# A change to a kernel

A Trainium2 kernel in raw Bass. Each change is traced through the code before it is run; then its result is given, and at the end why.

## The inputs

From the reference program:

~~~python
kernel_name = 'mk_adj_preln_d1_adj_256_ce24c2'
_drawn_inputs = setup_inputs
def setup_inputs(seed: int = 0):
    np.random.seed(seed)
    _w = jnp.asarray
    def _rec_inputs():
        import jax
        import jax.numpy as jnp
        _gk = jax.random.key(seed)
        x = -0.000929 + 1 * jax.random.normal(jax.random.fold_in(_gk, 1), (8192, 256), jnp.float32)
        _a = jax.random.bernoulli(jax.random.fold_in(_gk, 2), 0.000488281, (8192, 8192))
        adj = _a.astype(jnp.int32)
        return x, adj
    x, adj = _rec_inputs()
    def _L0_gnn_setup():
        import jax, jax.numpy as jnp
        import numpy as np
        N, IN_F, H, D = (4096, 256, 4, 64)
        NEG_SLOPE = 0.2
        key = jax.random.key(seed)
        ks = jax.random.split(key, 8)
        s_w = 1.0 / np.sqrt(H * D)
        s_u = 1.0
        return {'inputs': jax.random.normal(ks[0], (N, IN_F), jnp.float32), 'adj_mat': jax.random.randint(ks[1], (N, N), 0, 2, jnp.int32), 'weight': jax.random.normal(ks[2], (IN_F, H * D), jnp.float32) * s_w, 'weight_u': jax.random.normal(ks[3], (H, D, 1), jnp.float32) * s_u, 'weight_v': jax.random.normal(ks[4], (H, D, 1), jnp.float32) * s_u, 'bias': jax.random.normal(ks[5], (1, H * D), jnp.float32) * s_w, 'proj_w': jax.random.normal(ks[6], (H * D, IN_F), jnp.float32) * (1.0 / np.sqrt(IN_F)), 'proj_b': jax.random.normal(ks[7], (H * D,), jnp.float32) * (1.0 / np.sqrt(IN_F))}
    _L0_gnn_all = _L0_gnn_setup()
    _L0_gnn_in = {k: v for k, v in _L0_gnn_all.items() if k in ('weight', 'weight_u', 'weight_v', 'bias', 'proj_w', 'proj_b', )}
    del _L0_gnn_all
    return {
        "x": x,
        "adj": adj,
        "L0_gnn_weight": _L0_gnn_in["weight"],
        "L0_gnn_weight_u": _L0_gnn_in["weight_u"],
        "L0_gnn_weight_v": _L0_gnn_in["weight_v"],
        "L0_gnn_bias": _L0_gnn_in["bias"],
        "L0_gnn_proj_w": _L0_gnn_in["proj_w"],
        "L0_gnn_proj_b": _L0_gnn_in["proj_b"],
    }
def setup_inputs(seed=0):
    import zlib
    import numpy as np
    out = dict(_drawn_inputs(seed))
    spreads = {}
    factors = {}
    for name, (base, spread) in spreads.items():
        noise = np.random.default_rng([zlib.crc32(name.encode()), seed]).standard_normal(out[name].shape)
        drawn = base * np.exp(spread * noise) if base else spread * noise
        out[name] = jnp.asarray(drawn.astype(out[name].dtype))
    for name, factor in factors.items():
        out[name] = (out[name] * factor).astype(out[name].dtype)
    return out
~~~

## The kernel

This version passes the check below. Parts that the changes do not touch are left out, as marked.

~~~python
from contextlib import ExitStack
import concourse.bass as bass
from concourse import mybir
ALU = mybir.AluOpType
ACT = mybir.ActivationFunctionType
F32 = mybir.dt.float32
BF16 = mybir.dt.bfloat16
I32 = mybir.dt.int32
U32 = mybir.dt.uint32
AX_X = mybir.AxisListType.X
P = 128
SLOTS = 16
OWN = 5
SPILL = SLOTS - OWN
BLOCKS = OWN + 1
BITS = 8
LOAD = 4
UNITS = 2
HELD = 4
GS = 2
RING = 3
FIRST = 16
LAST = 16383
NEG = -1e30
SLOPE = 0.2
EPS = 1e-5
class Steps:
    def __init__(self, sem):
        self.sem, self.n = sem, 0
    def __call__(self, ins):
        ins.then_inc(self.sem, 1)
        self.n += 1
        return self.n
def gat_kernel(nc, x, adj, weight, weight_u, weight_v, bias, proj_wT, proj_b, out):
    N, D = x.shape
    H, HD = weight_u.shape[0], weight_u.shape[1]
    HF = H * HD
    KC = D // P
    TILES = N // P
    WORDS = N // BITS
    UT = BITS // UNITS
    BANKS = WORDS // 512
    CANDS = 64
    SEG = WORDS // (CANDS // 8)
    ROW = HF + H
    LOADS = TILES // LOAD
    assert 2 * N - 1 == LAST and LOADS == FIRST
    groups = [(t, GS) for t in range(0, TILES, GS)]
    G = len(groups)
    LATE = G - 2
    counts = [2, 1] * (G // 2 - 2) + [2] * 3
    counts += [0] * (G + 2 - len(counts))
    assert sum(counts) == TILES - FIRST and counts[LATE] == GS and counts[LATE + 1] == 0
    picks = [list(range(FIRST + sum(counts[:g]), FIRST + sum(counts[:g + 1]))) for g in range(G + 2)]
    for g in range(1, G - 1):
        assert FIRST + sum(counts[:g]) >= groups[g][0] + groups[g][1]
    AHEAD = [g for g in range(1, LATE) if FIRST + sum(counts[:g - 1]) >= groups[g][0] + GS]
    gathers = [sum(BLOCKS * groups[q][1] for q in range(g % RING, g + 1, RING)) for g in range(G)]
    R_OFF, R_ROW, R_F2, R_F1 = SLOTS, SLOTS + 1, SLOTS + 2, SLOTS + 2 + H
    REC = R_F1 + H
    SENT = R_F1 - OWN
    E_OFF, E_ROW, E_F2 = R_OFF - OWN, R_ROW - OWN, R_F2 - OWN
    with ExitStack() as ctx:
        def sb(name, shape, dt=F32):
            return ctx.enter_context(nc.sbuf_tensor(name, shape, dt))
        def ps(name, shape):
            return ctx.enter_context(nc.psum_tensor(name, shape, F32))
        def sem(name):
            return ctx.enter_context(nc.semaphore(name))
        table = nc.dram_tensor("support_table", (N, ROW), F32, kind="Internal").ap()
        adj_raw = sb("adj_raw", [P, HELD, UT, WORDS], I32)
        base = sb("base", [P, TILES, HF])
# ... lines 73 to 75 left out
        WIDE = RING * GS * BLOCKS * ROW
        att = sb("att", [P, WIDE])
        gathered = att[:, :].rearrange("p (r b k c) -> p r b k c", r=RING, b=GS, k=BLOCKS)
        XN = 2 * LOAD * D
        x_in = att[:, 0:XN].rearrange("p (b i d) -> p b i d", b=2, i=LOAD)
        xhat = att[:, XN:2 * XN].rearrange("p (b i d) -> p b i d", b=2, i=LOAD)
        SN = 2 * 2 * LOAD * ROW
        stage = att[:, 2 * XN:2 * XN + SN].rearrange("p (b h i c) -> p b h i c", b=2, h=2, i=LOAD)
        assert 2 * XN + SN <= WIDE
        uv_tmp = base[:, TILES - 4:].rearrange("p (q c) d -> p q c d", q=2)
        uv_row = base[:, TILES - 6:TILES - 4]
# ... lines 87 to 91 left out
        before = sb("before", [P, P], BF16)
# ... lines 93 to 119 left out
        held = sb("held", [P, GS, SPILL])
        slot_pen = sb("slot_pen", [P, RING, GS, SPILL])
        mid = sb("mid", [P, GS])
        reach = sb("reach", [P, GS])
        distance = sb("distance", [P, GS, P])
        onehot = sb("onehot", [P, 2, GS, P])
        hT = onehot[:].rearrange("p a b m -> p a (b m)")
        onehotT = sb("onehotT", [P, RING, GS, P])
        edge_rec = sb("edge_rec", [P, 2, GS, SENT])
        edge_slot = sb("edge_slot", [P, GS])
        slot_hot = sb("slot_hot", [P, 2, GS, SPILL])
        slot_nbr = sb("slot_nbr", [P, GS, SPILL])
        edge_nbr = sb("edge_nbr", [P, GS])
        idx = sb("idx", [P, RING, GS, BLOCKS], U32)
        score = sb("score", [P, GS, BLOCKS, H])
        void = sb("void", [P, GS, BLOCKS, H])
# ... lines 136 to 156 left out
        def buffer_of(t):
            return 0 if t <= FIRST else (t - FIRST) % 2
# ... lines 159 to 179 left out
        s_idx_own = sem("own_indices_ready")
# ... lines 181 to 188 left out
        s_cleared = sem("ring_slot_cleared")
# ... lines 190 to 250 left out
        POOL_CONSTS = 18
        W_LOADS = 2 * KC + 4
        block = ctx.enter_context(nc.Block())
        @block.sync
        def _(sp):
            def load_x(g):
                if g >= 2:
                    sp.wait_ge(s_xhat, LOAD * (g - 1))
                    sp.wait_ge(s_basev, LOAD * (g - 1))
                sp.dma_start(x_in[:, g % 2].rearrange("p i d -> p (i d)"), x_v[g]).then_inc(s_x_in[g % 2], 16)
            def load_adj(t):
                for u in range(UNITS):
                    n = UNITS * t + u
                    if n >= HELD:
                        sp.wait_ge(s_adj_used, n - HELD + 1)
                    sp.dma_start(adj_raw[:, n % HELD].rearrange("p s e -> p (s e)"),
                                 adj_v[t // LOAD, t % LOAD, u]).then_inc(s_adj_in[n % HELD], 16)
            load_x(0)
            for dst, src in ((uv_row[:, 0, :], weight_u.rearrange("h d o -> o (h d)")),
                             (uv_row[:, 1, :], weight_v.rearrange("h d o -> o (h d)")),
                             (bias_row[:, :], bias),
                             (projb_row, proj_b.rearrange("(o d) -> o d", o=1))):
                sp.dma_start(dst, src.to_broadcast([P, HF])).then_inc(s_w_in, 16)
            for c in range(KC):
                sp.dma_start(w_all[:, c, 0, 0:HF], proj_wT[c * P:(c + 1) * P, :]).then_inc(s_w_in, 16)
                sp.dma_start(w_all[:, c, 1, 0:HF], weight[c * P:(c + 1) * P, :]).then_inc(s_w_in, 16)
            load_adj(0)
            load_x(1)
            load_adj(1)
            for g in range(2, LOADS):
                load_adj(g)
                load_x(g)
            for t in range(LOADS, TILES):
                load_adj(t)
            for g in range(LOADS - 1):
                sp.wait_ge(s_out, LOAD * (g + 1))
                sp.dma_start(out_v[g], base[:, LOAD * g:LOAD * (g + 1)].rearrange("p i d -> p (i d)")).then_inc(s_stored, 16)
            for t in range(TILES - LOAD, TILES):
                sp.wait_ge(s_out, t + 1)
                sp.dma_start(out_rows[t // LOAD, t % LOAD], base[:, t]).then_inc(s_stored, 16)
            sp.wait_ge(s_stored, 16 * (LOADS - 1 + LOAD))
            sp.wait_ge(s_flag, 1)
            with sp.If(sp.value_load(flag[0:1, 0:1], min_val=0, max_val=1) > 0):
                with sp.Fori(0, LOADS) as gi:
                    for qi in range(LOAD):
                        i = LOAD * gi + qi
                        sp.wait_ge(d_init, i + 1)
                        sp.dma_start(dn_x, x_rows[gi, qi]).then_inc(d_x_in, 16)
                        sp.dma_start(dn_adj, adj_rows[gi, qi]).then_inc(d_adj_in, 16)
                        with sp.Fori(0, LOADS) as gc:
                            for qc in range(LOAD):
                                c = LOAD * gc + qc
                                sp.wait_ge(d_acc, TILES * i + c + i + 1)
                                sp.dma_start(dn_sup, table_rows[gc, qc]).then_inc(d_sup_in, 16)
                        sp.wait_ge(d_out, i + 1)
                        sp.dma_start(out_rows[gi, qi], dn_out).then_inc(d_stored, 16)
                sp.wait_ge(d_stored, 16 * TILES)
        @block.tensor
        def _(pe):
            def transposes(t):
                pe.wait_ge(s_xhat, t + 1)
                if t >= 2:
                    pe.wait_ge(s_hT, t - 1)
                for c in range(KC):
                    mm = nc.tensor.transpose(ps_t[t % 2][:, c * P:(c + 1) * P],
                                             xhat[:, t // LOAD % 2, t % LOAD, c * P:(c + 1) * P], ident[:])
                mm.then_inc(s_xT, 1)
            def project(t):
                pe.wait_ge(s_hT, t + 1)
                if t >= 2:
                    pe.wait_ge(s_staged, t - 1)
                for half in range(2):
                    for c in range(KC):
                        mm = nc.tensor.matmul(ps_proj[t % 2][:, half, 0:ROW], hT[:, t % 2, c * P:(c + 1) * P],
                                              w_all[:, c, half, :], start=(c == 0), stop=(c == KC - 1))
                mm.then_inc(s_proj, 1)
            def pack_places(t):
                if buffer_of(t) == 1 and t == FIRST + 1:
                    pe.wait_ge(s_staged, TILES)
                elif t > 0:
                    pe.wait_ge(s_words_seen, t if t <= FIRST else t - 1)
                for k in range(BANKS):
                    nc.tensor.matmul(ps_words[buffer_of(t)][:, k * 512:(k + 1) * 512], ones_row[:],
                                     place[:, k * 512:(k + 1) * 512], start=True, stop=False)
            def pack_unit(t, u):
                n = UNITS * t + u
                pe.wait_ge(s_adj_in[n % HELD], 16 * (n // HELD + 1))
                for s in range(UT):
                    for k in range(BANKS):
                        mm = nc.tensor.matmul(ps_words[buffer_of(t)][:, k * 512:(k + 1) * 512],
                                              pack_w[:, u * UT + s, :], adj_low[:, n % HELD, s, k * 512:(k + 1) * 512],
                                              start=False, stop=(u == UNITS - 1 and s == UT - 1))
                mm.then_inc(s_adj_used, 1)
            pe.wait_ge(s_pool_const, POOL_CONSTS)
            pe.wait_ge(s_dve_const, 9)
            pack_places(0)
            for u in range(UNITS):
                pack_unit(0, u)
            pe.wait_ge(s_w_in, 16 * W_LOADS)
            pe.wait_ge(s_uv, 2 * KC)
            for g in range(LOADS):
                for q in range(LOAD + 1):
# ... lines 353 to 356 left out
                    if q == 1:
                        pack_places(g + 1)
                    if q > 0 and q % (LOAD // UNITS) == 0:
                        pack_unit(g + 1, q // (LOAD // UNITS) - 1)
            def offsets(g):
                first, size = groups[g]
                pe.wait_ge(s_spilled, g + 1)
                if g > 0:
                    pe.wait_ge(s_rec_sb, g)
                nc.tensor.matmul(ps_list[:, 0:size], before[:], spilled[:, first:first + size], start=True, stop=True)
                nc.tensor.matmul(ps_list[:, GS:GS + size], minus_mid[:], spilled[:, first:first + size],
                                 start=True, stop=True).then_inc(s_offset, 1)
            def edge_records(g):
                first, size = groups[g]
                pe.wait_ge(s_onehot, g + 1)
                pe.wait_ge(s_filed, g + 1)
                for b in range(size):
                    mm = nc.tensor.matmul(ps_rec[:, b], onehot[:, g % 2, b], record[:, first + b, OWN:R_F1],
                                          start=True, stop=True)
                mm.then_inc(s_rec, 1)
            def row_scores(g):
                pe.wait_ge(s_score, g + 1)
                for b in range(groups[g][1]):
                    mm = nc.tensor.matmul(ps_row[:, b].rearrange("p k h -> p (k h)"), onehotT[:, g % RING, b],
                                          score_slot[:, b].rearrange("p k h -> p (k h)"), start=True, stop=True)
                mm.then_inc(s_row, 1)
            def edge_refs(g):
                pe.wait_ge(s_ref, g + 1)
                for b in range(groups[g][1]):
                    mm = nc.tensor.matmul(ps_ref[:, b], onehot[:, g % 2, b], row_ref[:, b], start=True, stop=True)
                mm.then_inc(s_refe, 1)
            def aggregate(g, b):
                if g > 0:
                    last, n = groups[g - 1]
                    pe.wait_ge(s_out, last + min(b, n - 1) + 1)
                pe.wait_ge(s_weighted, groups[g][0] + b + 1)
                for k in range(BLOCKS):
                    mm = nc.tensor.matmul(ps_agg[:, b, 0:ROW], ident[:] if k < OWN else onehotT[:, g % RING, b],
                                          gathered[:, g % RING, b, k], start=(k == 0), stop=(k == BLOCKS - 1))
                mm.then_inc(s_agg, 1)
            pe.wait_ge(s_staged, TILES)
            pack_places(FIRST + 1)
            for u in range(UNITS):
                pack_unit(FIRST + 1, u)
            for g in range(LATE):
                if g not in AHEAD:
                    offsets(g)
                if g in AHEAD:
                    edge_records(g)
                if g >= 2:
                    aggregate(g - 2, 0)
                if g not in AHEAD:
                    edge_records(g)
                if g > 0:
                    row_scores(g - 1)
                if g >= 2:
                    aggregate(g - 2, 1)
                if g > 0:
                    edge_refs(g - 1)
                if g + 1 in AHEAD:
                    offsets(g + 1)
                for t in picks[g]:
                    if t + 2 < TILES - 1:
                        pack_places(t + 2)
                        for u in range(UNITS):
                            pack_unit(t + 2, u)
            offsets(LATE)
            pack_places(TILES - 1)
            for u in range(UNITS // 2):
                pack_unit(TILES - 1, u)
            aggregate(LATE - 2, 0)
            edge_records(LATE)
            row_scores(LATE - 1)
            aggregate(LATE - 2, 1)
            for u in range(UNITS // 2, UNITS - 1):
                pack_unit(TILES - 1, u)
            edge_refs(LATE - 1)
            pack_unit(TILES - 1, UNITS - 1)
            offsets(LATE + 1)
            aggregate(LATE - 1, 0)
            edge_records(LATE + 1)
            row_scores(LATE)
            aggregate(LATE - 1, 1)
            edge_refs(LATE)
            aggregate(LATE, 0)
            row_scores(LATE + 1)
            edge_refs(LATE + 1)
            aggregate(LATE, 1)
            aggregate(LATE + 1, 0)
            pe.wait_ge(s_check, 1)
            nc.tensor.matmul(ps_list[0:1, 0:1], missed[:, 2:3], ones_f[:], start=True, stop=True)
            nc.tensor.matmul(ps_list[0:1, 64:64 + TILES], ones_b[:], spilled[:], start=True,
                             stop=True).then_inc(s_missed, 1)
            aggregate(LATE + 1, 1)
            pe.wait_ge(s_flag, 1)
            with pe.If(pe.value_load(flag[0:1, 0:1], min_val=0, max_val=1) > 0):
                def spread_f1(n):
                    pe.wait_ge(d_diag, n + 1)
                    nc.tensor.matmul(ps_f1, dn_ones, dn_diag, start=True, stop=True).then_inc(d_f1, 1)
                with pe.Fori(0, TILES) as i:
                    pe.wait_ge(d_base, 6 * i + 4)
                    for c in range(KC):
                        mm = nc.tensor.transpose(ps_list[:, c * P:(c + 1) * P], dn_xhat[:, c * P:(c + 1) * P], ident[:])
                    mm.then_inc(d_xT, 1)
                    pe.wait_ge(d_hT, i + 1)
                    for c in range(KC):
                        mm = nc.tensor.matmul(ps_agg[:, 1, 0:HF], hT[:, 0, c * P:(c + 1) * P], w_all[:, c, 0, 0:HF],
                                              start=(c == 0), stop=(c == KC - 1))
                    mm.then_inc(d_proj, 1)
# ... lines 466 to 480 left out
        def _(act):
            step = Steps(s_act)
            def deviation(g):
                act.wait_ge(s_stats, g + 1)
                nc.scalar.activation(std[:], mean_var[:, :, 1], ACT.Sqrt, bias=eps_col[:, 0:1]).then_inc(s_std, 1)
            def transposed(t):
                act.wait_ge(s_xT, t + 1)
                if t >= 2:
                    act.wait_ge(s_proj, t - 1)
                nc.scalar.activation(hT[:, t % 2, :], ps_t[t % 2][:, 0:KC * P], ACT.Relu).then_inc(s_hT, 1)
            def staged(t):
                act.wait_ge(s_proj, t + 1)
                nc.scalar.activation(stage[:, t // LOAD % 2, :, t % LOAD, :], ps_proj[t % 2][:, :, 0:ROW],
                                     ACT.Copy).then_inc(s_staged, 1)
            act.wait_ge(s_dve_const, 9)
            deviation(0)
            for g in range(LOADS):
                for q in range(LOAD + 1):
                    if q < LOAD:
                        transposed(LOAD * g + q)
                    if q == 1 and g >= 2:
                        act.wait_ge(s_based, LOAD * (g - 1))
                        act.wait_ge(s_rows_out[g % 2], 16 * (g // 2))
                    if q > 0:
                        staged(LOAD * g + q - 1)
                    if q == 2 and g + 1 < LOADS:
                        deviation(g + 1)
                act.wait_ge(s_staged, LOAD * (g + 1))
                act.dma_start(table_v[g], stage[:, g % 2, 1].rearrange("p i c -> p (i c)")).then_inc(s_rows_out[g % 2], 16)
            def clear(g, at=0, size=GS):
                if g >= RING:
                    act.wait_ge(s_agg, groups[g - RING][0] + at + size)
                nc.scalar.activation(gathered[:, g % RING, at:at + size, :, HF:],
                                     row_no[:, 0:size * BLOCKS * H].rearrange("p (b k h) -> p b k h", b=size, k=BLOCKS),
                                     ACT.Copy, scale=0.0, bias=NEG).then_inc(s_cleared, 1)
            def distances(g):
                first, size = groups[g]
                act.wait_ge(s_spilled, g + 1)
                if g > 0:
                    act.wait_ge(s_onehot, g)
                nc.scalar.activation(reach[:, 0:size], spilled[:, first:first + size], ACT.Square, scale=0.5)
                nc.scalar.activation(slot_pen[:, g % RING, 0:size], held[:, 0:size], ACT.Copy, scale=-NEG,
                                     bias=NEG).then_inc(s_slot_pen, 1)
                act.wait_ge(s_offset, g + 1)
                n = step(nc.scalar.activation(mid[:, 0:size], ps_list[:, GS:GS + size], ACT.Copy))
                nc.scalar.activation(record[:, first:first + size, R_OFF], ps_list[:, 0:size],
                                     ACT.Copy).then_inc(s_filed, 1)
                act.wait_ge(s_act, n)
                for b in range(size):
                    last = nc.scalar.activation(distance[:, b], edge_odd[:], ACT.Square, scale=0.5,
                                                bias=mid[:, b:b + 1])
                last.then_inc(s_distance, 1)
            def record_edges(g):
                size = groups[g][1]
                act.wait_ge(s_rec, g + 1)
                if g >= 2:
                    act.wait_ge(s_score, g - 1)
                nc.scalar.activation(edge_rec[:, g % 2, 0:size], ps_rec[:, 0:size], ACT.Copy).then_inc(s_rec_sb, 1)
            def exponential(g):
                size = groups[g][1]
                act.wait_ge(s_shifted, g + 1)
                for b in range(size):
                    last = nc.scalar.activation(gathered[:, g % RING, b, :, HF:], shifted[:, b], ACT.Exp)
                last.then_inc(s_exp, 1)
            distances(0)
            for g in range(LATE):
                record_edges(g)
                if g == 0:
                    for b in range(2):
                        act.wait_ge(s_rows_out[b], 16 * (LOADS // 2))
                    act.wait_ge(s_xhat, TILES)
                    act.wait_ge(s_xT, TILES)
                    act.wait_ge(s_based, TILES)
                    for q in range(RING):
                        clear(q)
                if g > 0 and g + 1 not in AHEAD:
                    exponential(g - 1)
                if g + 1 >= RING:
                    clear(g + 1)
                distances(g + 1)
                if g > 0 and g + 1 in AHEAD:
                    exponential(g - 1)
            clear(LATE + 1, 0, 1)
            record_edges(LATE)
            exponential(LATE - 1)
            clear(LATE + 1, 1, 1)
            distances(LATE + 1)
            record_edges(LATE + 1)
            exponential(LATE)
            exponential(LATE + 1)
            act.wait_ge(s_flag, 1)
            with act.If(act.value_load(flag[0:1, 0:1], min_val=0, max_val=1) > 0):
                with act.Fori(0, TILES) as i:
                    act.wait_ge(d_base, 6 * i + 2)
                    nc.scalar.activation(std[:, 0:1], mean_var[:, 0, 1:2], ACT.Sqrt,
                                         bias=eps_col[:, 0:1]).then_inc(d_std, 1)
                    act.wait_ge(d_xT, i + 1)
# ... lines 578 to 585 left out
        def _(pool):
# ... lines 587 to 610 left out
            const(pool.tensor_tensor(bias_row[:], bias_row[:], projb_row, ALU.add))
            assert const.n == POOL_CONSTS
            pool.wait_ge(s_pool_const, POOL_CONSTS)
            for t in range(TILES):
                g, q = t // LOAD, t % LOAD
                if q == 0:
                    pool.wait_ge(s_x_in[g % 2], 16 * (g // 2 + 1))
                pool.tensor_tensor(base[:, t], x_in[:, g % 2, q, :], bias_row[:], ALU.add).then_inc(s_basev, 1)
                pool.wait_ge(s_staged, t + 1)
                pool.tensor_copy(record[:, t, R_F2:].rearrange("p (a h) -> p a h", a=2), stage[:, g % 2, :, q, HF:])
                pool.wait_ge(s_basev, t + 1)
                pool.tensor_tensor(base[:, t], base[:, t], stage[:, g % 2, 0, q, 0:HF], ALU.add).then_inc(s_based, 1)
            for b in range(2):
                pool.wait_ge(s_rows_out[b], 16 * (LOADS // 2))
            def gather(g, b, k):
                pool.indirect_dma_start(gathered[:, g % RING, b, k, :], None, table,
                                        bass.IndirectOffsetOnAxis(idx[:, g % RING, b, k:k + 1], 0),
                                        bounds_check=N - 1, oob_is_err=False).then_inc(s_gather[g % RING], 16)
            def gather_own(g):
                pool.wait_ge(s_idx_own, g + 1)
                pool.wait_ge(s_cleared, g + 1)
                for b in range(groups[g][1]):
                    for k in range(OWN):
                        gather(g, b, k)
            def gather_spill(g):
                pool.wait_ge(s_idx_spill, g + 1)
                for b in range(groups[g][1]):
                    gather(g, b, OWN)
            for g in range(G - 1):
                gather_own(g)
                gather_spill(g)
            for b in range(GS):
                pool.wait_ge(s_idx_own, G + b)
                pool.wait_ge(s_cleared, G + b)
                for k in range(OWN):
                    gather(G - 1, b, k)
            gather_spill(G - 1)
        @block.vector
        def _(dve):
            v = nc.vector
            step = Steps(s_dve)
            const = Steps(s_dve_const)
            def after(n):
                dve.wait_ge(s_dve, n)
            const(v.memset(eps_col[:], EPS))
            const(v.memset(ones_f[:], 1.0))
            const(v.memset(ones_b[:], 1.0))
            const(v.memset(ones_row[:], 1.0))
            const(v.memset(bit_one[:], 1))
            const(v.memset(seg_top[:], 0.0))
            dve.wait_ge(s_pool_const, 11)
# ... lines 662 to 679 left out
            const(v.tensor_copy(missed[:, 3:4], ones_f[:]))
            assert const.n == 9
            def pick_words(t, at):
                ps = ps_words[buffer_of(t)]
                dve.wait_ge(s_adj_used, UNITS * (t + 1))
                for s in range(CANDS // 8):
                    last = v.max(cand[:, s * 8:(s + 1) * 8], ps[:, s * SEG:(s + 1) * SEG])
                last.then_inc(s_words_seen, 1)
                dve.wait_ge(s_words_seen, t + 1)
                v.tensor_tensor(seg_top[:], seg_top[:], cand[:, 7::8], ALU.max)
                after(step(v.max(words[:, at, 0:8], cand[:])))
                after(step(v.match_replace(cand_rest[:], words[:, at, 0:8], cand[:], 0.0)))
                return step(v.max(words[:, at, 8:16], cand_rest[:]))
            def split_words(first, size, n):
                k = size * SLOTS
                after(n)
                after(step(v.tensor_copy(words_i[:, 0:k], words[:, 0:size].rearrange("p b k -> p (b k)"))))
                wide = words_i[:, 0:k].unsqueeze(2).to_broadcast([P, k, BITS])
                v.tensor_tensor(marks[:, 0:k], wide, bit_mask[:].unsqueeze(1).to_broadcast([P, k, BITS]),
                                ALU.bitwise_and)
                after(step(v.scalar_tensor_tensor(codes_i[:, 0:k], wide, WORDS - 1,
                                                  bit_code[:].unsqueeze(1).to_broadcast([P, k, BITS]),
                                                  ALU.bitwise_and, ALU.bitwise_xor)))
                after(step(v.scalar_tensor_tensor(codes[:, 0:size].rearrange("p b e -> p (b e)"),
                                                  marks[:, 0:k].rearrange("p k b -> p (k b)"), 0.0,
                                                  codes_i[:, 0:k].rearrange("p k b -> p (k b)"), ALU.is_gt, ALU.mult)))
                for b in range(size):
                    t = first + b
                    after(step(v.max(record[:, t, 0:8], codes[:, b])))
                    after(step(v.match_replace(codes_rest[:], record[:, t, 0:8], codes[:, b], 0.0)))
                    n = step(v.max(record[:, t, 8:16], codes_rest[:]))
                return n
            for g in range(LOADS):
                dve.wait_ge(s_x_in[g % 2], 16 * (g // 2 + 1))
# ... lines 714 to 729 left out
                picked = split_words(g, 1, pick_words(g, 0))
            def list_own(g, at=0, size=GS):
                first = groups[g][0] + at
                mine = slice(at, at + size)
                after(picked)
                if g > 0:
                    dve.wait_ge(s_slot_pen, g)
                nbr = record[:, first:first + size, 0:SLOTS]
                n = step(v.tensor_single_scalar(held[:, mine], nbr[:, :, OWN:], 0.0, ALU.is_gt))
                if g >= RING:
                    dve.wait_ge(s_gather[g % RING], 16 * gathers[g - RING])
                v.tensor_scalar(idx[:, g % RING, mine, 0:OWN], nbr[:, :, 0:OWN], -1.0, float(LAST), ALU.mult,
                                ALU.add).then_inc(s_idx_own, 1)
                after(n)
                with nc.allow_low_precision(reason="counts up to 11 are exact"):
                    n = v.tensor_reduce(spilled[:, first:first + size], held[:, mine], AX_X, ALU.add)
                if at + size == GS:
                    n.then_inc(s_spilled, 1)
            def one_hot(g):
                size = groups[g][1]
                dve.wait_ge(s_distance, g + 1)
                for b in range(size):
                    last = v.tensor_scalar(onehot[:, g % 2, b], distance[:, b], reach[:, b:b + 1], None, ALU.is_lt)
                last.then_inc(s_onehot, 1)
            def list_spill(g):
                size = groups[g][1]
                rec = edge_rec[:, g % 2, 0:size]
                hot = slot_hot[:, g % 2, 0:size]
                dve.wait_ge(s_rec_sb, g + 1)
                after(step(v.tensor_scalar(edge_slot[:, 0:size], rec[:, :, E_OFF], -1.0, edge_at[:, 0:1], ALU.mult,
                                           ALU.add)))
                after(step(v.tensor_tensor(hot, slot_no[:].unsqueeze(1).to_broadcast([P, size, SPILL]),
                                           edge_slot[:, 0:size].unsqueeze(2).to_broadcast([P, size, SPILL]),
                                           ALU.is_equal)))
                after(step(v.tensor_tensor(slot_nbr[:, 0:size], hot, rec[:, :, 0:SPILL], ALU.mult)))
                after(step(v.tensor_reduce(edge_nbr[:, 0:size], slot_nbr[:, 0:size], AX_X, ALU.add)))
                v.tensor_scalar(idx[:, g % RING, 0:size, OWN], edge_nbr[:, 0:size], -1.0, float(LAST), ALU.mult,
                                ALU.add).then_inc(s_idx_spill, 1)
                for b in range(size):
                    v.tensor_scalar(onehotT[:, g % RING, b], row_no[:], rec[:, b, E_ROW:E_ROW + 1], None, ALU.is_equal)
            def scores(g):
                first, size = groups[g]
                rows = gathered[:, g % RING, 0:size]
                sc, vd = score[:, 0:size], void[:, 0:size]
                dve.wait_ge(s_gather[g % RING], 16 * gathers[g])
                f2 = record[:, first:first + size, R_F2:R_F1]
                v.tensor_tensor(sc[:, :, 0:OWN], rows[:, :, 0:OWN, HF:],
                                f2.unsqueeze(2).to_broadcast([P, size, OWN, H]), ALU.add)
                after(step(v.tensor_tensor(sc[:, :, OWN], rows[:, :, OWN, HF:],
                                           edge_rec[:, g % 2, 0:size, E_F2:], ALU.add)))
                flat = sc.rearrange("p b k h -> p (b k h)")
                after(step(v.scalar_tensor_tensor(flat, flat, SLOPE, flat, ALU.mult, ALU.max)))
                vflat = vd.rearrange("p b k h -> p (b k h)")
                after(step(v.tensor_single_scalar(vflat, flat, 0.0, ALU.is_equal)))
                own = row_score[:, 0:size, 0:OWN].rearrange("p b k h -> p b (k h)")
                v.scalar_tensor_tensor(own, vd[:, :, 0:OWN].rearrange("p b k h -> p b (k h)"), NEG,
                                       sc[:, :, 0:OWN].rearrange("p b k h -> p b (k h)"), ALU.mult, ALU.add)
                after(step(v.scalar_tensor_tensor(sc[:, :, OWN], vd[:, :, OWN], NEG, sc[:, :, OWN], ALU.mult,
                                                  ALU.add)))
                v.tensor_tensor(score_slot[:, 0:size],
                                slot_hot[:, g % 2, 0:size].unsqueeze(3).to_broadcast([P, size, SPILL, H]),
                                sc[:, :, OWN].unsqueeze(2).to_broadcast([P, size, SPILL, H]),
                                ALU.mult).then_inc(s_score, 1)
            def row_maximum(g):
                size = groups[g][1]
                dve.wait_ge(s_row, g + 1)
                dve.wait_ge(s_slot_pen, g + 1)
                after(step(v.tensor_tensor(row_score[:, 0:size, OWN:], ps_row[:, 0:size],
                                           slot_pen[:, g % RING, 0:size].unsqueeze(3).to_broadcast(
                                               [P, size, SPILL, H]), ALU.add)))
                after(step(v.tensor_reduce(row_max[:, 0:size], row_score[:, 0:size].rearrange("p b k h -> p b h k"),
                                           AX_X, ALU.max)))
                flat = row_max[:, 0:size].rearrange("p b h -> p (b h)")
                v.scalar_tensor_tensor(row_ref[:, 0:size].rearrange("p b h -> p (b h)"), flat, 0.1 * NEG, flat,
                                       ALU.is_gt, ALU.mult).then_inc(s_ref, 1)
            def shift(g):
                size = groups[g][1]
                dve.wait_ge(s_ref, g + 1)
                if g > 0:
                    dve.wait_ge(s_exp, g)
                v.tensor_tensor(shifted[:, 0:size, 0:OWN], row_score[:, 0:size, 0:OWN],
                                row_ref[:, 0:size].unsqueeze(2).to_broadcast([P, size, OWN, H]), ALU.subtract)
                dve.wait_ge(s_refe, g + 1)
                v.tensor_tensor(shifted[:, 0:size, OWN], score[:, 0:size, OWN], ps_ref[:, 0:size],
                                ALU.subtract).then_inc(s_shifted, 1)
            def weigh(g):
                dve.wait_ge(s_exp, g + 1)
                for b in range(groups[g][1]):
                    rows = gathered[:, g % RING, b]
                    r = rows[:, :, 0:HF].rearrange("p k (h d) -> p k h d", h=H)
                    v.tensor_tensor(r, r, rows[:, :, HF:].unsqueeze(3).to_broadcast([P, BLOCKS, H, HD]),
                                    ALU.mult).then_inc(s_weighted, 1)
            def output(g, b):
                t = groups[g][0] + b
                dve.wait_ge(s_agg, t + 1)
                after(step(v.tensor_single_scalar(denom[:, b], ps_agg[:, b, HF:ROW], 0.5, ALU.max)))
                after(step(v.reciprocal(rdenom[:, b], denom[:, b])))
                for h in range(H):
                    cols = slice(h * HD, (h + 1) * HD)
                    last = v.scalar_tensor_tensor(base[:, t, cols], ps_agg[:, b, cols], rdenom[:, b, h:h + 1],
                                                  base[:, t, cols], ALU.mult, ALU.add)
                last.then_inc(s_out, 1)
            list_own(0)
            for g in range(LATE):
                if g in AHEAD:
                    one_hot(g)
                n = pick_words(picks[g][0], 0)
                if g == 0:
                    dve.wait_ge(s_based, TILES)
                if g in AHEAD:
                    list_spill(g)
                else:
                    one_hot(g)
                if g > 0:
                    scores(g - 1)
                if g not in AHEAD:
                    list_spill(g)
                if g + 1 in AHEAD:
                    list_own(g + 1)
                if g > 0:
                    row_maximum(g - 1)
                if g >= 2:
                    output(g - 2, 0)
                for t in picks[g][1:]:
                    n = pick_words(t, 1)
                if g > 0:
                    shift(g - 1)
                picked = split_words(picks[g][0], len(picks[g]), n)
                if g + 1 not in AHEAD:
                    list_own(g + 1)
                if g >= 2:
                    output(g - 2, 1)
                if g > 0:
                    weigh(g - 1)
            picked = split_words(TILES - 2, 1, pick_words(TILES - 2, 0))
            list_own(LATE + 1, 0, 1)
            one_hot(LATE)
            scores(LATE - 1)
            list_spill(LATE)
            row_maximum(LATE - 1)
            output(LATE - 2, 0)
            shift(LATE - 1)
            output(LATE - 2, 1)
            picked = split_words(TILES - 1, 1, pick_words(TILES - 1, 0))
            list_own(LATE + 1, 1, 1)
            weigh(LATE - 1)
            one_hot(LATE + 1)
            scores(LATE)
            list_spill(LATE + 1)
            row_maximum(LATE)
            output(LATE - 1, 0)
            shift(LATE)
            output(LATE - 1, 1)
            weigh(LATE)
            scores(LATE + 1)
            output(LATE, 0)
            row_maximum(LATE + 1)
            v.tensor_reduce(missed[:, 0:1], record[:, :, SLOTS - 1], AX_X, ALU.max)
            after(step(v.tensor_reduce(missed[:, 1:2], seg_top[:], AX_X, ALU.max)))
            after(step(v.tensor_single_scalar(missed[:, 1:2], missed[:, 1:2], float(WORDS), ALU.is_ge)))
            v.tensor_tensor(missed[:, 2:3], missed[:, 1:2], missed[:, 0:1], ALU.add).then_inc(s_check, 1)
            shift(LATE + 1)
            weigh(LATE + 1)
            output(LATE, 1)
            output(LATE + 1, 0)
            output(LATE + 1, 1)
            dve.wait_ge(s_missed, 1)
            v.tensor_single_scalar(verdict[:, 0:1], ps_list[0:1, 0:1], 0.0, ALU.not_equal)
            after(step(v.tensor_reduce(verdict[:, 1:2], ps_list[0:1, 64:64 + TILES], AX_X, ALU.max)))
            after(step(v.tensor_single_scalar(verdict[:, 2:3], verdict[:, 1:2], float(P), ALU.is_gt)))
            v.tensor_tensor(flag[:], verdict[:, 0:1], verdict[:, 2:3], ALU.max).then_inc(s_flag, 1)
            dve.wait_ge(s_flag, 1)
            with dve.If(dve.value_load(flag[0:1, 0:1], min_val=0, max_val=1) > 0):
                LINKS = [8, 8]
                def dense_scores(i, c, second, link):
                    n = 2 * TILES * i + TILES * second + c
                    v.tensor_copy(dn_adjf, dn_adjp[:, bass.ds(c * P, P)])
                    v.tensor_tensor(dn_diag, ident[:].unsqueeze(1).to_broadcast([P, H, P]),
                                    record[:, bass.ds(c, 1), R_F1:].rearrange("p o h -> p h o").to_broadcast([P, H, P]),
                                    ALU.mult).then_inc(d_diag, 1)
                    dve.wait_ge(d_f1, n + 1)
                    link(v.tensor_tensor(dn_s, ps_f1, record[:, bass.ds(i, 1), R_F2:R_F1].rearrange(
                        "p o h -> p h o").to_broadcast([P, H, P]), ALU.add))
                    link(v.scalar_tensor_tensor(dn_s, dn_s, SLOPE, dn_s, ALU.mult, ALU.max))
                    link(v.tensor_tensor(dn_s, dn_s, dn_adjf.unsqueeze(1).to_broadcast([P, H, P]), ALU.mult))
                    link(v.tensor_scalar(dn_zero, dn_s, 0.0, NEG, ALU.is_equal, ALU.mult))
                    link(v.tensor_tensor(dn_s, dn_s, dn_zero, ALU.add))
                def chain(at, second):
                    n = [0]
                    def link(ins):
                        n[0] += 1
                        ins.then_inc(d_chain[second], 1)
                        dve.wait_ge(d_chain[second], LINKS[second] * at + n[0])
                    return n, link
                with dve.Fori(0, TILES) as i:
                    v.memset(dn_acc, 0.0).then_inc(d_tail, 1)
# ... lines 926 to 952 left out
                    with dve.Fori(0, TILES) as c:
                        n, link = chain(TILES * i + c, 0)
                        dense_scores(i, c, 0, link)
                        link(v.tensor_reduce(dn_part, dn_s, AX_X, ALU.max))
                        link(v.tensor_tensor(dn_max, dn_max, dn_part, ALU.max))
                        link(v.scalar_tensor_tensor(dn_ref, dn_max, 0.1 * NEG, dn_max, ALU.is_gt, ALU.mult))
                        assert n[0] == LINKS[0]
                    with dve.Fori(0, TILES) as c:
                        at = TILES * i + c
# ... lines 962 to 971 left out
                        dve.sem_inc(d_acc)
                    v.tensor_single_scalar(dn_den, dn_den, 0.5, ALU.max).then_inc(d_tail, 1)
                    dve.wait_ge(d_tail, 8 * i + 6)
                    v.reciprocal(dn_rden, dn_den).then_inc(d_tail, 1)
# ... lines 976 to 981 left out
def kernel(x, adj, L0_gnn_weight, L0_gnn_weight_u, L0_gnn_weight_v, L0_gnn_bias, L0_gnn_proj_w, L0_gnn_proj_b):
# ... lines 983 to 991 left out
    for name, a in given.items():
        a = _np.ascontiguousarray(a)
        arrays[f"in_{name}"] = a
        args.append(nc.dram_tensor(f"in_{name}", a.shape, _mybir.dt.from_np(a.dtype), kind="ExternalInput").ap())
    out = nc.dram_tensor("out", tuple(x.shape), F32, kind="ExternalOutput").ap()
# ... lines 997 to 1000 left out
~~~

## The check

Each version is built for the chip and then run in the instruction-level simulator with its race detector on. The run must end, and the outputs must be finite and agree with the reference within bounds. A version can fail by a data race, a semaphore race, a deadlock, NaN or inf, wrong values, a read of memory that it has not written, or a refusal by the build. The simulator fills memory that was never written with NaN and refuses most reads of bytes that still belong to an earlier tile.

## Change 1, to the kernel above

~~~diff
--- before.py
+++ after.py
@@ -54,7 +54,11 @@
     picks = [list(range(FIRST + sum(counts[:g]), FIRST + sum(counts[:g + 1]))) for g in range(G + 2)]
     for g in range(1, G - 1):
         assert FIRST + sum(counts[:g]) >= groups[g][0] + groups[g][1]
-    AHEAD = [g for g in range(1, LATE) if FIRST + sum(counts[:g - 1]) >= groups[g][0] + GS]
+    AHEAD = [g for g in range(G) if FIRST + sum(counts[:max(g - 1, 0)]) >= groups[g][0] + GS]
+    SOLO = len(AHEAD)
+    assert AHEAD == list(range(SOLO)) and RING <= SOLO < LATE
+    def listed(g, b):
+        return g + 1 if g < SOLO else SOLO + GS * (g - SOLO) + b + 1
     gathers = [sum(BLOCKS * groups[q][1] for q in range(g % RING, g + 1, RING)) for g in range(G)]
     R_OFF, R_ROW, R_F2, R_F1 = SLOTS, SLOTS + 1, SLOTS + 2, SLOTS + 2 + H
     REC = R_F1 + H
@@ -398,22 +402,21 @@
             pack_places(FIRST + 1)
             for u in range(UNITS):
                 pack_unit(FIRST + 1, u)
+            offsets(0)
             for g in range(LATE):
-                if g not in AHEAD:
+                if g >= SOLO:
                     offsets(g)
-                if g in AHEAD:
+                else:
                     edge_records(g)
-                if g >= 2:
-                    aggregate(g - 2, 0)
-                if g not in AHEAD:
+                for b in range(GS):
+                    if g >= 2:
+                        aggregate(g - 2, b)
+                if g >= SOLO:
                     edge_records(g)
                 if g > 0:
                     row_scores(g - 1)
-                if g >= 2:
-                    aggregate(g - 2, 1)
-                if g > 0:
                     edge_refs(g - 1)
-                if g + 1 in AHEAD:
+                if g + 1 < SOLO:
                     offsets(g + 1)
                 for t in picks[g]:
                     if t + 2 < TILES - 1:
@@ -421,17 +424,16 @@
                         for u in range(UNITS):
                             pack_unit(t + 2, u)
             offsets(LATE)
+            aggregate(LATE - 2, 0)
             pack_places(TILES - 1)
             for u in range(UNITS // 2):
                 pack_unit(TILES - 1, u)
-            aggregate(LATE - 2, 0)
             edge_records(LATE)
             row_scores(LATE - 1)
+            edge_refs(LATE - 1)
+            for u in range(UNITS // 2, UNITS):
+                pack_unit(TILES - 1, u)
             aggregate(LATE - 2, 1)
-            for u in range(UNITS // 2, UNITS - 1):
-                pack_unit(TILES - 1, u)
-            edge_refs(LATE - 1)
-            pack_unit(TILES - 1, UNITS - 1)
             offsets(LATE + 1)
             aggregate(LATE - 1, 0)
             edge_records(LATE + 1)
@@ -443,11 +445,11 @@
             edge_refs(LATE + 1)
             aggregate(LATE, 1)
             aggregate(LATE + 1, 0)
+            aggregate(LATE + 1, 1)
             pe.wait_ge(s_check, 1)
             nc.tensor.matmul(ps_list[0:1, 0:1], missed[:, 2:3], ones_f[:], start=True, stop=True)
             nc.tensor.matmul(ps_list[0:1, 64:64 + TILES], ones_b[:], spilled[:], start=True,
                              stop=True).then_inc(s_missed, 1)
-            aggregate(LATE + 1, 1)
             pe.wait_ge(s_flag, 1)
             with pe.If(pe.value_load(flag[0:1, 0:1], min_val=0, max_val=1) > 0):
                 def spread_f1(n):
@@ -553,13 +555,17 @@
                     act.wait_ge(s_based, TILES)
                     for q in range(RING):
                         clear(q)
-                if g > 0 and g + 1 not in AHEAD:
+                if g + 1 >= SOLO:
+                    for b in range(GS):
+                        clear(g + 1, b, 1)
+                elif g + 1 >= RING:
+                    clear(g + 1)
+                if g + 1 < SOLO:
+                    distances(g + 1)
+                if g > 0:
                     exponential(g - 1)
-                if g + 1 >= RING:
-                    clear(g + 1)
-                distances(g + 1)
-                if g > 0 and g + 1 in AHEAD:
-                    exponential(g - 1)
+                if g + 1 >= SOLO:
+                    distances(g + 1)
             clear(LATE + 1, 0, 1)
             record_edges(LATE)
             exponential(LATE - 1)
@@ -626,24 +632,24 @@
                 pool.indirect_dma_start(gathered[:, g % RING, b, k, :], None, table,
                                         bass.IndirectOffsetOnAxis(idx[:, g % RING, b, k:k + 1], 0),
                                         bounds_check=N - 1, oob_is_err=False).then_inc(s_gather[g % RING], 16)
-            def gather_own(g):
-                pool.wait_ge(s_idx_own, g + 1)
-                pool.wait_ge(s_cleared, g + 1)
-                for b in range(groups[g][1]):
+            def gather_own(g, *only):
+                for b in only or range(groups[g][1]):
+                    pool.wait_ge(s_idx_own, listed(g, b))
+                    pool.wait_ge(s_cleared, listed(g, b))
                     for k in range(OWN):
                         gather(g, b, k)
             def gather_spill(g):
                 pool.wait_ge(s_idx_spill, g + 1)
                 for b in range(groups[g][1]):
                     gather(g, b, OWN)
-            for g in range(G - 1):
+            for g in range(SOLO):
                 gather_own(g)
-                gather_spill(g)
-            for b in range(GS):
-                pool.wait_ge(s_idx_own, G + b)
-                pool.wait_ge(s_cleared, G + b)
-                for k in range(OWN):
-                    gather(G - 1, b, k)
+                if g + 1 < SOLO:
+                    gather_spill(g)
+            for g in range(SOLO, G):
+                gather_own(g, 0)
+                gather_spill(g - 1)
+                gather_own(g, 1)
             gather_spill(G - 1)
         @block.vector
         def _(dve):
@@ -812,9 +818,9 @@
                 dve.wait_ge(s_refe, g + 1)
                 v.tensor_tensor(shifted[:, 0:size, OWN], score[:, 0:size, OWN], ps_ref[:, 0:size],
                                 ALU.subtract).then_inc(s_shifted, 1)
-            def weigh(g):
+            def weigh(g, *only):
                 dve.wait_ge(s_exp, g + 1)
-                for b in range(groups[g][1]):
+                for b in only or range(groups[g][1]):
                     rows = gathered[:, g % RING, b]
                     r = rows[:, :, 0:HF].rearrange("p k (h d) -> p k h d", h=H)
                     v.tensor_tensor(r, r, rows[:, :, HF:].unsqueeze(3).to_broadcast([P, BLOCKS, H, HD]),
@@ -831,32 +837,42 @@
                 last.then_inc(s_out, 1)
             list_own(0)
             for g in range(LATE):
-                if g in AHEAD:
+                due = [t for t in picks[g] if g + 1 >= SOLO and t < groups[g + 2][0]]
+                if 0 < g < SOLO:
                     one_hot(g)
+                if g + 1 >= SOLO and groups[g + 1][0] < picks[g][0]:
+                    list_own(g + 1, 0, 1)
                 n = pick_words(picks[g][0], 0)
+                if due:
+                    picked = split_words(due[0], 1, n)
+                    list_own(g + 1, due[0] % GS, 1)
                 if g == 0:
                     dve.wait_ge(s_based, TILES)
-                if g in AHEAD:
+                if g == 0 or g >= SOLO:
+                    one_hot(g)
+                else:
                     list_spill(g)
-                else:
-                    one_hot(g)
                 if g > 0:
                     scores(g - 1)
-                if g not in AHEAD:
+                if g == 0 or g >= SOLO:
                     list_spill(g)
-                if g + 1 in AHEAD:
+                if g + 1 < SOLO:
                     list_own(g + 1)
-                if g > 0:
-                    row_maximum(g - 1)
                 if g >= 2:
                     output(g - 2, 0)
+                if g > 0:
+                    row_maximum(g - 1)
                 for t in picks[g][1:]:
-                    n = pick_words(t, 1)
+                    n = pick_words(t, 0 if due else 1)
                 if g > 0:
                     shift(g - 1)
-                picked = split_words(picks[g][0], len(picks[g]), n)
-                if g + 1 not in AHEAD:
-                    list_own(g + 1)
+                if due:
+                    for t in picks[g][1:]:
+                        picked = split_words(t, 1, n)
+                        if t in due:
+                            list_own(g + 1, t % GS, 1)
+                else:
+                    picked = split_words(picks[g][0], len(picks[g]), n)
                 if g >= 2:
                     output(g - 2, 1)
                 if g > 0:
@@ -869,28 +885,30 @@
             row_maximum(LATE - 1)
             output(LATE - 2, 0)
             shift(LATE - 1)
-            output(LATE - 2, 1)
+            weigh(LATE - 1, 0)
             picked = split_words(TILES - 1, 1, pick_words(TILES - 1, 0))
             list_own(LATE + 1, 1, 1)
-            weigh(LATE - 1)
+            weigh(LATE - 1, 1)
             one_hot(LATE + 1)
+            output(LATE - 2, 1)
             scores(LATE)
             list_spill(LATE + 1)
             row_maximum(LATE)
             output(LATE - 1, 0)
             shift(LATE)
+            weigh(LATE, 0)
             output(LATE - 1, 1)
-            weigh(LATE)
+            weigh(LATE, 1)
             scores(LATE + 1)
             output(LATE, 0)
             row_maximum(LATE + 1)
+            shift(LATE + 1)
+            weigh(LATE + 1)
+            output(LATE, 1)
             v.tensor_reduce(missed[:, 0:1], record[:, :, SLOTS - 1], AX_X, ALU.max)
             after(step(v.tensor_reduce(missed[:, 1:2], seg_top[:], AX_X, ALU.max)))
             after(step(v.tensor_single_scalar(missed[:, 1:2], missed[:, 1:2], float(WORDS), ALU.is_ge)))
             v.tensor_tensor(missed[:, 2:3], missed[:, 1:2], missed[:, 0:1], ALU.add).then_inc(s_check, 1)
-            shift(LATE + 1)
-            weigh(LATE + 1)
-            output(LATE, 1)
             output(LATE + 1, 0)
             output(LATE + 1, 1)
             dve.wait_ge(s_missed, 1)
~~~

### Trace

1. Hunks in order.
 - Setup: `AHEAD` is recomputed, and `SOLO` and `listed(g, b)` are new.
 - PE loop: `offsets(0)` is hoisted. Both `aggregate(g - 2, b)` now precede `row_scores(g - 1)`. Touches `ps_agg`, `ps_row`, `ps_ref`, `ps_list`, `ps_rec`.
 - PE tail: `aggregate(LATE - 2, 0)` moves ahead of the packing and `edge_refs(LATE - 1)` ahead of the last `pack_unit`; the `missed` matmuls move after `aggregate(LATE + 1, 1)`.
 - ACT: one clear per tile from group `SOLO`, `s_cleared`; `exponential` and `distances` change order.
 - Pool: per-tile own gathers, with the previous group's spill gather between them; `idx`, `gathered`, `s_gather`.
 - DVE loop: `weigh(g, *only)`, `due`, per-tile `list_own`, and `output(g - 2, 0)` before `row_maximum(g - 1)`.
 - DVE tail: weighs are split, `output(LATE - 2, 1)` moves later and the `missed` work moves later.

2. Constants. TILES=64, G=32, LATE=30. `counts` is 2,1 fourteen times, then 2,2,2. Tiles picked before group g, with the 16 included: g=25:54, 26:55, 27:57, 28:58, 29:60, 30:62. The `AHEAD` test at g=25 is 16+36=52>=52, at 26 it is 54>=54, at 27 it is 55>=56 (false), and at 28..31 it is 57>=58, 58>=60, 60>=62, 62>=64 (all false). g=0 gives 16>=2. So `AHEAD` is 0..26 and SOLO=27; `assert AHEAD == list(range(SOLO)) and RING <= SOLO < LATE` holds.

3. Do the `s_idx_own` values match `listed`? `list_own(0)` gives 1 and groups 1..26 give 2..27.
 - g=26: picks 55,56. `groups[27][0]=54 < 55`, so `list_own(27,0,1)` gives 28; due=[55] gives `list_own(27,1,1)`, 29.
 - g=27: picks [57], 56<57, giving 30 and 31.
 - g=28: picks 58,59, both due, 58<58 false, giving 32 and 33.
 - g=29: picks 60,61, giving 34 and 35.
 - Tail: 36 and 37.
 `listed(31,1)` = 27+8+1+1 = 37. No tile is listed twice, and b=0 always comes first, so the `s_spilled` increment at `at + size == GS` follows both reductions.

4. Is each tile split before it is listed? Tile 54 is picks[25], split at the end of trip 25; `after(picked)` covers it. Tile 56 is split in trip 26 outside `due` and listed in trip 27. In trip 28, `pick_words(59, 0)` overwrites `words[:, 0]` after tile 58's waited `tensor_copy` into `words_i`. No early read of `record` remains.

5. Do the `s_cleared` values match? The first three clears give 1..3, `clear(3)` at g=2 through `clear(26)` at g=25 give 4..27, then two each for 27..30 give 28..35, and the tail gives 36 and 37. The same table as `listed`. The guard `groups[g - RING][0] + at + size` for `clear(27,0,1)` is 49, tile 48 aggregated: the exact slot being reused.

6. Can `held` be overwritten before ACT copies it to `slot_pen`? `list_own(28,0,1)` runs early in trip 27 and waits `s_slot_pen` >= 28, which is `distances(27)`. ACT runs that in trip 26 after `exponential(25)`, which needs `shift(25)` from DVE trip 26. Satisfied without DVE trip 27. At 29, 30 and 31 the same offset holds: `distances(30)` follows `exponential(28)`, whose `shift(28)` is in trip 29.

7. Pool order: can `scores(26)` starve? Pool issues own(26), own(27,0), spill(26), own(27,1). own(27,0) needs `s_idx_own` 28 (DVE trip 26) and `s_cleared` 28 (`aggregate(24,0)`, PE trip 26). spill(26) needs `s_idx_spill` 27, from `list_spill(26)` in the same DVE trip. `scores(26)` is in trip 27, so it is fed. For 28: own(28,0) waits for `aggregate(25,0)` at PE trip 27; ACT reaches the clear after `record_edges(27)`, fed by `edge_records(27)`, which needs `one_hot(27)`. That is ahead of `scores(26)` and never waits for spill(27). No cycle.

8. Could `s_gather` be met by foreign increments? Group g+3 uses the same semaphore, but `list_own(g+3)` waits `16 * gathers[g]` first, each half included. The interleaved own(27) and spill(26) use semaphores 0 and 2. Each wait needs all of its group's DMAs, so the Trainium skill's "DMA: Bandwidth & Descriptors" warning about two transfers filling one count does not bite: where DVE first waits for a count, in `scores`, it is the full total of everything issued on that semaphore.

9. PE loop reorder. `aggregate(g-2,1)` waits `s_out` for `output(g-3,1)` and `s_weighted` for `weigh(g-2)`, both in DVE trip g-1, so placing it before `row_scores(g-1)` adds no backward dependence. DVE's earlier `output(g-2,0)` needs only `aggregate(g-2,0)`. The two b halves are 260 fp32 each; a matmul output stays in one bank and `aggregate(g,b)` waits for the read of its own half. The Trainium skill's "PSUM — Partial Sum Buffer" calls for guarding by bank. `offsets` keeps its `s_rec_sb` wait, `edge_records` its `s_filed` wait, and `row_scores(g)` follows `scores(g)`, which stays after `shift(g-1)`.

10. Packing order. PE trip 26 packs 57 and 58; 58 waits `s_words_seen` 57, `pick_words(56)`, which DVE reaches after `row_maximum(25)`; PE has already issued `row_scores(25)`. Trip 29 packs only 62; tile 63 is packed in the tail after `s_words_seen` 62. No circular wait.

11. DVE tail. `list_own(31,0,1)` waits `gathers[28]`, consumed by `scores(28)` in trip 29. `one_hot(30)`, `scores(29)` and `list_spill(30)` need `edge_records(30)`, behind `aggregate(28,0)` (weighted in trip 29). `shift(29)` needs `edge_refs(29)`, now issued before the last pack unit. `weigh(29,0)` needs `exponential(29)`, which follows `record_edges(30)` and `shift(29)`. `only` is `(0,)`, a truthy tuple, so `only or range` picks tile 0; `s_weighted` becomes 59, then 60.

12. Does moving `output(28,1)` expose `onehotT`? `list_spill(31)` writes slot 31%3=1, last read by `aggregate(28,1)`. The moved output still precedes `list_spill(31)` and waits `s_agg` 58. Before it, `one_hot(31)` needs `distances(31)`, behind `clear(31,1,1)` on `s_agg` 58, which waits only on `s_weighted` 58 and `s_out` 56, already past. The `onehot` slot is free because `shift(29)` waited `s_refe` 30.

13. Last trips. `aggregate(29,1)` waits `s_out` 58, the moved output, issued before `scores(30)`. `edge_refs(30)` follows `row_maximum(30)`. `aggregate(30,0)` takes `s_out` 59 and `s_weighted` 61, and `output(30,0)` follows. `shift(31)` and `weigh(31)` give 64; `output(30,1)` takes `s_agg` 62 and brings `s_out` to 62, which `aggregate(31,1)` needs. DVE raises `s_check` independently, then drains 31's outputs. The `missed` matmuls write `ps_list` after `s_check`, long after ACT's last read of it, and only `s_missed` follows.

14. Rings elsewhere. `slot_pen` slot g%3 is rewritten by `distances(g)` after `s_spilled` g+1, later than `row_maximum(g-3)`. `edge_rec` waits `s_score`. `shifted` waits `s_exp`. `s_out` still rises in tile order, so SP's stores are right. At g=0 the order (pick, `s_based` wait, `one_hot`, `list_spill`) protects `hT` under `onehot`.

15. Weighing. No order, count or slot disagreement appeared. The riskiest new access is the single-tile own gather into a ring slot for groups 27..30, closed by `pool.wait_ge(s_cleared, listed(g, b))` with the clear's `s_agg` wait. The residual doubt is PSUM placement in the lines left out. The forecast is a pass.

Verdict before the run: it passes the check (chance of passing: 92 in 100).

### Result

The version passed the check. It also gave the right result on a Trainium2 chip.

## Why change 1 passed

A near version failed with a data race:

~~~text
RaceCondition: Single-core race (core 0)
WRITE(idx) without proper synchronization with prior op READ(idx) that updates rows_gathered0 to 1744, but this WRITE only waited on rows_gathered0 >= 1728.
Prior Instruction I-6281 :  PL DMACopy out=[dt.float32@att_set:[[9360, 128], [1, 260]]] in=[dt.float32@support_table_set:[[260, 8192], [1, 260]], dt.uint32@idx_set:[[36, 128], [1, 1]], R[Pool_val_8191_6279]] queue=qPoolDynamic mode=Copy oob_is_err=False cce_op=AluOpType.bypass single_packet=False ant_dge_precooked=False  update:S[rows_gathered0]+=16
[cut]
~~~

From that version to this one:

~~~diff
--- before.py
+++ after.py
@@ -841,4 +841,6 @@
                 if 0 < g < SOLO:
                     one_hot(g)
+                if g + 1 >= SOLO and groups[g + 1][0] < picks[g][0]:
+                    list_own(g + 1, 0, 1)
                 n = pick_words(picks[g][0], 0)
                 if due:
@@ -857,6 +859,4 @@
                 if g + 1 < SOLO:
                     list_own(g + 1)
-                elif groups[g + 1][0] < picks[g][0]:
-                    list_own(g + 1, 0, 1)
                 if g >= 2:
                     output(g - 2, 0)
~~~

The easiest place to break was the order in which the two tiles of one group are listed. `s_idx_own` only counts, and Pool reads its value as a name: `listed(27, 0)` is 28 and `listed(27, 1)` is 29. Tile 0 of group 27 must therefore raise it to 28.

In trip 26 `picks` is 55, 56 and `due` is [55], so the due branch runs `list_own(27, 1, 1)`. The added lines before `pick_words` run `list_own(27, 0, 1)` first, since 54 < 55. Trip 27 repeats this for group 28, since 56 < 57. For groups 29 and 30 both tiles are due and go in order, and the tail lists group 31 in order.

The near version kept that call in the later `elif`, after the due branch. Tile 1 then made the count 28, and Pool passed the wait for tile 0 and gathered with a column of `idx` that DVE had yet to write.

The message fits. 1728 is 16 x 108, the `gathers[24]` that `list_own` waits for. 1744 is one gather more, the first of group 27, and it reads the first `idx` element. The write is that of `list_own(27, 0, 1)`: in the printed code no other write of that element comes after a wait for 1728 on this semaphore. The rule comes from the code and the message: a counting wait short of the full total may not protect its buffer if the increments do not come in the order the waiter assumes.

The trace in hindsight. The forecast was right. Step 3 decided it: the values 28 to 37 and "b=0 always comes first" recount correctly, though it tied the order only to `s_spilled`.
Step 1, "`edge_refs(LATE - 1)` ahead of the last `pack_unit`", and step 11, "now issued before the last pack unit": with UNITS = 2 it was already ahead of `pack_unit(TILES - 1, 1)`; `aggregate(LATE - 2, 1)` moved behind that unit.
Step 1, "`exponential` and `distances` change order": they do not. For groups 1 to 26 `distances(g + 1)` already came before `exponential(g - 1)`, and from group 27 it already came after. What moved, for groups 27 to 30, is the clear, now ahead of `exponential(g - 1)`.
Step 11, "`one_hot(30)`, `scores(29)` and `list_spill(30)` need `edge_records(30)`": only `list_spill(30)` does; `edge_records(30)` itself waits for `one_hot(30)`.
Step 9 rested on the left-out `ps_agg` declaration; the simulator pass and the correct chip result settle that doubt for these runs.

To carry over. When one count stands for several per-tile pieces and a change splits or moves the producers, list the increments in program order for every branch and compare each with the piece its waiter takes it to mean.
